# A change to a kernel

A Trainium2 kernel in raw Bass. Each change is traced through the code before it is run; then its result is given, and at the end why.

## The inputs

The reference program's inputs, by name, type and shape:

~~~text
x: float32 [2, 1024, 256]
ctx_1024: float32 [2, 64, 256]
L0_attn_W_in: float32 [256, 64]
L0_attn_b_in: float32 [64]
L0_attn_W_gate: float32 [256, 256]
L0_attn_b_gate: float32 [256]
L0_attn_W_out: float32 [256, 256]
L0_attn_b_out: float32 [256]
L0_attn_A: float32 [64, 64]
L0_attn_Bm: float32 [64, 64]
L0_attn_C: float32 [256, 64]
L0_attn_D: float32 [256, 64]
L0_xattn_Wq: float32 [256, 256]
L0_xattn_bq: float32 [256]
L0_xattn_Wk: float32 [256, 256]
L0_xattn_bk: float32 [256]
L0_xattn_Wv: float32 [256, 256]
L0_xattn_bv: float32 [256]
L0_xattn_Wo: float32 [256, 256]
L0_xattn_bo: float32 [256]
L0_ffn_Wr: float32 [256, 8]
L0_ffn_br: float32 [8]
L0_ffn_W_up: float32 [4, 256, 682]
L0_ffn_b_up: float32 [4, 682]
L0_ffn_W_down: float32 [8, 682, 256]
L0_ffn_b_down: float32 [8, 256]
~~~

## The kernel

This version passes the check below. Parts that the changes do not touch are left out, as marked.

~~~python
from contextlib import ExitStack
import concourse.bass as bass
from concourse import mybir
def decoder_block(
    nc, x, ctx, w_in, b_in, w_gate, b_gate, w_out, b_out, a_mat, b_mat, c_mat, d_mat,
    wq, bq, wk, bk, wv, bv, wo, bo, wr, br, w_up, b_up, w_down, b_down, out,
):
# ... lines 8 to 13 stand in the diff
    KC = D // P
    TOK = B * T
    L = 8
    CH = T // L
    NT = TOK // P
    NB = 4
    BLK = TOK // NB
    TPB = BLK // P
    NS = w_in.shape[1]
    SE = ctx.shape[1]
    DK = 16
    HD = D // DK
    PR = HD // 2
    E = wr.shape[1]
    TOP = TOK // E
    NG = w_up.shape[0]
    GS = E // NG
    F = w_up.shape[2]
    FC = -(-F // P)
    FP = FC * P
    FR = F - (FC - 1) * P
    assert 3 * FR + 2 == P
    RW = D + E
    EPS = 1e-5
    SCALE = DK ** -0.5
# ... lines 39 to 44 stand in the diff
    UNITS = range(LAG["z1"], NT + LAG["lg"] + 1)
    LEVELS = [1 << k for k in range(7)]
    SOFTMAX_AT = (slice(0, NT - TPB), slice(NT - TPB, NT))
    es = ExitStack()
    with es:
        def dram(name, shape):
            return nc.dram_tensor(name, shape, F32, kind="Internal").ap()
        routed = dram("routed_rows", (TOK, RW))
# ... lines 53 to 59 stand in the diff
            if at is None:
                at = top[0]
                top[0] += size
            assert at + size <= 229344, (name, at + size)
            t = nc.alloc_sbuf_tensor_at(name, shape, dt, offset=at)
            offset_of[name] = at
            end_of[name] = at + size
            return t
        offset_of, end_of = {}, {}
        ident = place("ident", [P, P], F32)
        ones_f = place("ones_f", [P, P], F32)
        ones_r = place("ones_r", [P, P], F32R)
        ones_b = place("ones_b", [P, P], BF16)
# ... lines 73 to 78 stand in the diff
        col_i = place("col_i", [P, P], I32)
        col_f = place("col_f", [P, P], F32)
        colm_i = place("colm_i", [P, P], I32)
        col7_f = place("col7_f", [P, P], F32)
        half_mask = place("half_mask", [P, 2], F32)
        mask_hi3 = place("mask_hi3", [P, 8], F32)
        mask_lo3 = place("mask_lo3", [P, 8], F32)
        mask_16 = place("mask_16", [P, 16], F32)
        steps = place("steps", [P, ROUNDS, 8], F32)
        first = place("first", [P, 2, 4], F32)
        low_count = place("low_count", [P, 3], BF16)
        reset_g = place("reset_g", [P, E, NT], BF16)
        reset_e = place("reset_e", [P, E * B, NT // B], BF16)
        tok_i = place("tok_i", [P, NT], I32)
        junk_m = place("junk_m", [P, 1], F32)
# ... lines 94 to 100 stand in the diff
        edge = place("edge", [P, 4], F32)
        row_f = place("row_f", [P, 1], F32)
        stack_low = place("stack_low", [P, 2], F32)
        stack_sign = place("stack_sign", [P, 2], F32)
        stack_one = place("stack_one", [P, 2], F32)
        b_in_c = place("b_in_c", [P, 1], F32)
        b_gate_c = place("b_gate_c", [P, KC], F32)
        bq_c = place("bq_c", [P, KC], F32)
        bk_c = place("bk_c", [P, KC], F32)
        bv_all = place("bv_all", [P, D], F32)
        br_all = place("br_all", [P, E], F32)
        b_up_c = place("b_up_c", [P, NG, FC], F32)
        wr_s = place("wr_s", [P, KC, 32], F32)
        LGT = place("LGT", [P, P], F32)
        bn6 = place("bn6", [P, 3 * NT, 6], F32)
# ... lines 116 to 189 left out
        idx = place("idx", [P, NT], I32)
# ... lines 191 to 195 left out
        OHH = place("OHH", [P, NT, 16, E], F16, offset_of["MH"])
        OHL = place("OHL", [P, NT, 16, E], F16, end_of["OHH"])
        OHT = place("OHT", [P, NT, 16, E], F16, end_of["OHL"])
        token_b = place("token_b", [P, NT, P], F16, end_of["OHT"])
# ... lines 200 to 208 left out
        row_id = place("row_id", [P, TOK], I32, offset_of["Y"])
# ... lines 210 to 217 left out
        bits = place("bits", [P, 2, P], I32)
# ... lines 219 to 221 left out
        junk = place("junk", [P, 2, P], BF16)
        junk_a = place("junk_a", [P, P], BF16)
        junk_n = place("junk_n", [P, 3], BF16)
        cand = place("cand", [P, ROUNDS + 1, 4], F32)
        follow = place("follow", [P, ROUNDS, 4], F32)
        over = place("over", [P, ROUNDS], F32)
        high_end = place("high_end", [P, 4], F32)
        cnt = place("cnt", [P, ROUNDS, 3], BF16)
        low_end = place("low_end", [P, 4], I32)
        thr_i = place("thr_i", [P, 1], I32)
        junk_f = place("junk_f", [P, 2, 72], F32)
        rt = place("rt", [P, E], F32)
        gt = place("gt", [P, E, NT], BF16)
        ge = place("ge", [P, E, NT], BF16)
# ... lines 236 to 246 stand in the diff
        assert top[0] <= end_of["ML"]
        bank = [es.enter_context(nc.psum_tensor(f"bank{k}", [P, 512], F32)) for k in range(8)]
        step_table = bank[7][:, 256:256 + 8 * ROUNDS].rearrange("p (r j) -> p r j", j=8)
        high_part = bank[7][:, 384:385].bitcast(I32)
        ident_e = bank[7][:, 392:392 + E]
        def sem(name):
            return es.enter_context(nc.semaphore(name))
        filled = [sem(f"filled{k}") for k in range(8)]
        moved = [sem(f"moved{k}") for k in range(8)]
        def live(g, stage):
            return 0 <= g - LAG[stage] < NT
        def batch_of(g, later):
            t = g - LAG["lg"] - later
            return t // TPB if 0 <= t < NT and t % TPB == TPB - 1 else None
# ... lines 261 to 365 left out
        product("pg", 4)
# ... lines 367 to 370 left out
        expert_steps = [("gt", 0)]
        for e in range(E):
# ... lines 373 to 375 left out
            if 0 < e < E - 1:
                expert_steps.append(("gt", e + 1))
            expert_steps.append(("up", e, 1))
            if e == 0:
                expert_steps.append(("gt", 1))
# ... lines 381 to 383 left out
        for step in expert_steps:
            if step[0] == "up":
                product(step, UP_BANKS[(step[1] * FPAIRS + step[2]) % len(UP_BANKS)])
            if step == ("gt", 0):
                product("first_rows", 3)
            if step[0] == "gt":
# ... lines 390 to 395 left out
        def bank_of(name):
            return bank[turn_of[name][0]]
        def wait_filled(eng, name):
            k, u = turn_of[name]
            eng.wait_ge(filled[k], u + 1)
        def wait_moved(eng, name):
            k, u = turn_of[name]
            eng.wait_ge(moved[k], u + 1)
# ... lines 404 to 409 left out
        def sem_filled(name):
            return filled[turn_of[name][0]]
        def sem_moved(name):
            return moved[turn_of[name][0]]
# ... lines 414 to 431 left out
            sem(n) for n in ("kf_made", "kh_made", "kl_made", "ks_in", "sel_made", "vb_made", "vb_init")]
        KS_IN = 16 * 3 * (PR // KC)
        ln_stats, ln_var, ln_pool, ln_scale = sem("ln_stats"), sem("ln_var"), sem("ln_pool"), sem("ln_scale")
        ln3_shift, ln1_out, ln2_out = sem("ln3_shift"), sem("ln1_out"), sem("ln2_out")
        ln2_out_dve = sem("ln2_out_dve")
        ln3_out, ln3_out_dve = sem("ln3_out"), sem("ln3_out_dve")
        step_made = sem("step_made")
        q_hi, qs_in = sem("q_hi"), [sem("qs_in0"), sem("qs_in1")]
        bo_added = sem("bo_added")
        rec_made = sem("rec_made")
        low_digit, sel_in, qm_made, qm_in = \
            sem("low_digit"), sem("sel_in"), sem("qm_made"), [sem("qm_in0"), sem("qm_in1")]
        nm_hi, nm_made = sem("nm_hi"), sem("nm_made")
        ath_made = sem("ath_made")
        lm_made, ex_made, s2_made, routed_made = [
# ... lines 447 to 454 stand in the diff
        wu_in, wd_in = [sem("wu_in0"), sem("wu_in1")], [sem("wd_in0"), sem("wd_in1")]
        wd_masked, wu_zero, stack_masks = sem("wd_masked"), sem("wu_zero"), sem("stack_masks")
        wu_hi, wu_lo_pool, wu_lo_dve = sem("wu_hi"), sem("wu_lo_pool"), sem("wu_lo_dve")
        wd_hi, wd_lo, wd_lo_dve = sem("wd_hi"), sem("wd_lo"), sem("wd_lo_dve")
        fth_made = sem("fth_made")
        mid_made, mh_made = sem("mid_made"), sem("mh_made")
        y_in = [sem(f"y_in{q}") for q in range(NT // 2)]
        y_out = sem("y_out")
        rows_ready, rows_made = sem("rows_ready"), sem("rows_made")
        outh_made = sem("outh_made")
        dve_step, act_step, pool_step = sem("dve_step"), sem("act_step"), sem("pool_step")
        def chain(eng, s):
            count = [0]
            def link(ins):
                count[0] += 1
                ins.then_inc(s, 1)
                eng.wait_ge(s, count[0])
# ... lines 472 to 476 left out
        def _(sp):
# ... lines 478 to 486 left out
            with nc.allow_non_contiguous_dma(reason="short bias columns"):
                sp.dma_start(b_gate_c[:], b_gate.rearrange("(c p) -> p c", p=P)).then_inc(bias1_in, 16)
                sp.dma_start(b_out_all[:], b_out.rearrange("(a n) -> a n", a=1).to_broadcast([P, D]))\
# ... lines 490 to 495 left out
                sp.dma_start(bv_all[:], bv.rearrange("(a n) -> a n", a=1).to_broadcast([P, D])).then_inc(kv_in, 16)
# ... lines 497 to 499 left out
            with nc.allow_non_contiguous_dma(reason="short bias columns"):
                sp.dma_start(bo_all[:], bo.rearrange("(a n) -> a n", a=1).to_broadcast([P, D]))\
                    .then_inc(bias2_in, 16)
                sp.dma_start(br_all[:], br.rearrange("(a n) -> a n", a=1).to_broadcast([P, E]))\
# ... lines 504 to 522 left out
            for n in range(NB):
# ... lines 524 to 539 left out
                sp.dma_start(QS[KQ:P, r, 2:PR, :].bitcast(F32),
                             NMT[0:32, r:r + 1, :].to_broadcast([32, PR - 2, BLK]).bitcast(F32))\
# ... lines 542 to 552 left out
            def load_down(e):
# ... lines 554 to 563 left out
                sp.dma_start(WDR[3 * FR:P, e % 2, FC - 1, :], b_down[e:e + 1, :].to_broadcast([2, D]))\
# ... lines 565 to 597 left out
        def _(pool):
# ... lines 599 to 601 left out
            pool.memset(ones_b[:], 1.0).then_inc(ones_made, 1)
            link(pool.memset(ident[:], 0.0))
            pool.affine_select(out=ident[:], in_=ident[:], compare_op=ALU.not_equal, fill=1.0,
# ... lines 605 to 607 left out
            pool.tensor_copy(mx_s[NS:P, NS:P], ident[NS:P, NS:P]).then_inc(mx_made, 1)
# ... lines 609 to 623 left out
            link(pool.memset(reset_g[:], 1.0))
            link(pool.memset(reset_g[:, :, 0:1], 0.0))
            link(pool.memset(reset_e[:], 1.0))
            link(pool.memset(reset_e[:, :, 0:1], 0.0))
# ... lines 628 to 647 left out
            link(pool.tensor_tensor(stack_low[:, 0:1], edge[:, 0:1], edge[:, 1:2], ALU.subtract))
            link(pool.tensor_tensor(stack_low[:, 1:2], edge[:, 1:2], edge[:, 2:3], ALU.subtract))
            link(pool.tensor_tensor(stack_low[:, 1:2], stack_low[:, 1:2], edge[:, 3:4], ALU.add))
            link(pool.tensor_scalar(stack_sign[:], stack_low[:], -2.0, 1.0, ALU.mult, ALU.add))
            pool.tensor_tensor(stack_sign[:, 0:1], stack_sign[:, 0:1], edge[:, 2:3], ALU.subtract)\
# ... lines 653 to 655 left out
            for n in range(NB):
                wait_filled(pool, ("xt", n, KC - 1))
                xs = X[:, TPB * n:TPB * (n + 1), 0:D]
                pool.tensor_tensor(xs, xs, b_out_all[:].unsqueeze(1).to_broadcast([P, TPB, D]), ALU.add)\
                    .then_inc(xb_added, 1)
            pool.wait_ge(head_masks, 1)
            for c in range(KC):
                wait_moved(pool, ("kt", c))
                for b in range(B):
                    pool.tensor_tensor(
                        KM[:, b, c], kt_s[:, c, b * SE:(b + 1) * SE].unsqueeze(1).to_broadcast([P, HD // KC, SE]),
                        mask_hi3[:].unsqueeze(2).to_broadcast([P, HD // KC, SE]), ALU.mult).then_inc(km_made, 1)
# ... lines 668 to 670 left out
            pool.tensor_tensor(kl_s[:], kf_s[:], kh_s[:].bitcast(F32), ALU.subtract).then_inc(kl_made, 1)
            pool.wait_ge(kl_made, 1)
            def scale(k, width=1, shifted=True):
                at = slice(k, k + width)
                pool.wait_ge(ln_var, k + width)
                link(pool.tensor_scalar(var_eps[:, at].unsqueeze(2), mean_var[:, at, 1:2], EPS, None, ALU.add))
# ... lines 677 to 679 left out
                if shifted:
                    pool.tensor_scalar(shift[:, k:k + 1], mean_var[:, k, 0:1], rstd[:, k:k + 1], -1.0,
                                       ALU.mult, ALU.mult).then_inc(ln_scale, 1)
            for g in UNITS:
# ... lines 684 to 686 left out
                if n is not None:
# ... lines 688 to 691 left out
                    pool.tensor_tensor(xs, xs, bo_all[:].unsqueeze(1).to_broadcast([P, TPB, D]), ALU.add)\
                        .then_inc(bo_added, 1)
                if live(g, "z2"):
# ... lines 695 to 697 left out
                    if t < BY_POOL:
                        pool.tensor_scalar(X[:, t, 0:D], X[:, t, 0:D], mean_var[:, k, 0:1], rstd[:, k:k + 1],
                                           ALU.subtract, ALU.mult).then_inc(ln2_out, 1)
            phase2_over(pool)
            pool.memset(WUR[:, :, :, F + 2 * FR:FP], 0.0).then_inc(wu_zero, 1)
            def up_low(g):
                pool.wait_ge(wu_hi, g + 1)
                pool.tensor_tensor(WUL[:, g % 2], WUR[:, g % 2], WUH[:, g % 2].bitcast(F32), ALU.subtract)\
                    .then_inc(wu_lo_pool, 1)
            def down_low(e):
# ... lines 708 to 711 left out
                pool.tensor_scalar(last, last, stack_low[:, 1:2], None, ALU.mult).then_inc(wd_masked, 1)
                pool.tensor_tensor(WDL[:, e % 3, 0:FC - 1], WDR[:, e % 2, 0:FC - 1],
                                   WDH[:, e % 3, 0:FC - 1].bitcast(F32), ALU.subtract)
                pool.wait_ge(wd_masked, e + 1)
                pool.tensor_tensor(WDL[:, e % 3, FC - 1], last, WDH[:, e % 3, FC - 1].bitcast(F32), ALU.add)\
# ... lines 717 to 730 left out
            for e in range(E - 1):
                if e:
                    pool.wait_ge(scattered[e - 1], 32)
                for h in range(2):
                    wait_moved(pool, ("dn", e, h))
                    pool.indirect_dma_start(
                        summed, bass.IndirectOffsetOnAxis(ap=idx[:, 2 * e + h:2 * e + h + 1].bitcast(U32), axis=0),
                        OUT[:, (2 * e + h) % 4, :], None, compute_op=ALU.add).then_inc(scattered[e], 16)
# ... lines 739 to 741 left out
        def _(act):
# ... lines 743 to 759 left out
            for n in range(NB):
# ... lines 761 to 769 left out
                act.activation(TW[:, n + 1, :], bank[5][0:NS, 0:NS], ACT.Copy).then_inc(moved[5], 1)
# ... lines 771 to 778 left out
            for i in range(L):
                if POWER_AT.get(i, 256) < 256:
                    m = POWER_AT[i]
                    wait_filled(act, ("tw", m))
                    act.activation(TW[:, 4 + i, :], bank[5][0:NS, 0:NS], ACT.Copy).then_inc(moved[5], 1)
                if i == 0:
                    act.wait_ge(bias1_in, 16 * 3)
                if i == 1:
                    wait_filled(act, "cd")
                    act.activation(cdt_s[:], bank[0][:, 0:D], ACT.Copy).then_inc(moved[0], 1)
                    wait_filled(act, "ctx")
                    for c in range(KC):
                        got = bank[1][:, c * P:(c + 1) * P].rearrange("p (b s) -> p b s", b=B)
                        last = act.activation(ctd_s[:, c], got.unsqueeze(2).to_broadcast([P, B, 2, SE]), ACT.Copy)
                    last.then_inc(moved[1], 1)
                if i == 4:
                    wait_filled(act, "w1")
                    act.activation(W1[:], bank[3][:, 0:D], ACT.Copy).then_inc(moved[3], 1)
# ... lines 797 to 801 left out
            for k in range(len(LEVELS)):
# ... lines 803 to 805 left out
                if k in KT_AT:
                    c = KT_AT[k]
                    wait_filled(act, ("kt", c))
                    act.activation(kt_s[:, c], bank[c][:, 0:B * SE], ACT.Identity, bias=bk_c[:, c:c + 1])\
                        .then_inc(moved[c], 1)
# ... lines 811 to 842 left out
            for g in UNITS:
                n = block_of(g, "x1t")
                if n is not None:
                    for c in range(KC):
# ... lines 847 to 850 left out
                        act.activation(X1[n][:, c], bank[c][:], ACT.Copy).then_inc(moved[c], 1)
# ... lines 852 to 855 left out
                for half in range(2):
# ... lines 857 to 859 left out
                    if half == 0 and block_of(g, "nmt") is not None:
# ... lines 861 to 870 left out
                        act.activation(QS[KQ:P, n % 2, 0, :], bank[0][0:32, :], ACT.Copy).then_inc(qm_made, 1)
                        act.activation(NMT[0:32, n % 2, :], bank[0][0:32, :], ACT.Copy).then_inc(moved[0], 1)
# ... lines 873 to 933 left out
            def tokens_spread(part):
                at = slice(part * NT // 2, (part + 1) * NT // 2)
                act.activation(token_b[:, at], token_f[:, at].unsqueeze(2).to_broadcast([P, NT // 2, P]), ACT.Copy)\
# ... lines 937 to 973 left out
            for step in expert_steps:
                e = step[1]
                if step[0] == "gt":
# ... lines 977 to 992 left out
            for h in range(2):
                wait_filled(act, ("dn", E - 1, h))
                act.activation(OUTH[:, h], bank[3 + h][:, 0:D], ACT.Copy, scale=XG[:, NT - 2 + h, D + E - 1:D + E])\
# ... lines 996 to 999 left out
        def _(pe):
            order = [0] * 8
            def turn(name):
# ... lines 1003 to 1005 left out
                if u:
                    pe.wait_ge(moved[k], u)
                return bank[k]
# ... lines 1009 to 1017 left out
            def keep_busy(b, n):
                for _ in range(n):
                    pe.matmul(bank[b][:, :], ones_b[:], ones_b[:].unsqueeze(1).to_broadcast([P, 4, P]),
                              start=True, stop=True)
            ALLP = slice(None)
            def power(m):
# ... lines 1024 to 1032 left out
                pe.matmul(o[0:NS, 0:width * NS], TW[:, l, :], rhs, start=True, stop=True).then_inc(filled[4], 1)
                if m < 256:
                    o = turn(("tw", m))
                    pe.matmul(o[0:NS, 0:NS], own, TW[:, l, :], start=True, stop=True).then_inc(filled[5], 1)
            def x_transposed(n):
                pe.wait_ge(x_in[n], 16)
                for c in range(KC):
                    o = turn(("xt", n, c))
                    for s in range(TPB):
                        last = pe.transpose(o[:, s * P:(s + 1) * P], X[:, TPB * n + s, c * P:(c + 1) * P], ident[:])
# ... lines 1043 to 1047 left out
            for n in range(NB):
                if n + 1 < NB:
                    x_transposed(n + 1)
                if n == 0:
                    pe.wait_ge(ab_in, 48)
                    o = turn("ab")
                    pe.transpose(o[0:NS, 0:P], ab_s[:, :], ident[:]).then_inc(filled[3], 1)
# ... lines 1055 to 1063 left out
            def scan_constants():
                pe.wait_ge(cd_in, 32)
                o = turn("cd")
                for c in range(KC):
                    last = pe.transpose(o[:, c * P:(c + 1) * P], cd_s[:, c, :], ident[:])
                last.then_inc(filled[0], 1)
                pe.wait_ge(kv_in, 80)
                o = turn("ctx")
                for c in range(KC):
                    last = pe.transpose(o[:, c * P:(c + 1) * P], ctx_s[:, c * P:(c + 1) * P], ident[:])
                last.then_inc(filled[1], 1)
            def output_weight():
# ... lines 1076 to 1078 left out
                pe.matmul(o[:, 0:D], mx_s[:], cdt_s[:], start=True, stop=True).then_inc(filled[3], 1)
# ... lines 1080 to 1109 left out
            for k, d in enumerate(LEVELS):
# ... lines 1111 to 1121 left out
                if k in KT_AT:
# ... lines 1123 to 1128 left out
                    last.then_inc(filled[m], 1)
                if k in V_AT:
# ... lines 1131 to 1135 left out
                    last.then_inc(filled[4 + b], 1)
# ... lines 1137 to 1169 left out
            def transposed(n):
                pe.wait_ge(ln1_out, TPB * (n + 1))
                for c in range(KC):
                    o = turn(("x1t", n, c))
                    for s in range(TPB):
                        last = pe.transpose(o[:, s * P:(s + 1) * P], X[:, TPB * n + s, c * P:(c + 1) * P], ident[:])
                    last.then_inc(filled[c], 1)
# ... lines 1177 to 1193 left out
            def maxima_transposed(n):
                pe.wait_ge(nm_made, TPB * (n + 1))
                o = turn(("nmt", n))
                for s in range(TPB):
                    last = pe.transpose(o[0:32, s * P:(s + 1) * P],
                                        NMS[:, n % 2, s].rearrange("p j l h -> p (j l h)").bitcast(F32), ident[:])
                last.then_inc(filled[0], 1)
# ... lines 1201 to 1226 left out
            def attention_transposed(t):
                wait_moved(pe, ("pv", t))
                o = turn(("att", t))
                for c in range(KC):
                    last = pe.transpose(o[:, c * P:(c + 1) * P], ATT[:, t % TPB, c * P:(c + 1) * P], ident[:])
# ... lines 1232 to 1238 left out
            def x2_transposed(t):
                pe.wait_ge(*((ln2_out, t + 1) if t < BY_POOL else (ln2_out_dve, t - BY_POOL + 1)))
                o = turn(("x2t", t))
                for c in range(KC):
                    last = pe.transpose(o[:, c * P:(c + 1) * P], X[:, t, c * P:(c + 1) * P], ident[:])
# ... lines 1244 to 1256 left out
            def logits_transposed(n):
                o = turn(("lgt", n))
                wait_moved(pe, ("lg", n))
                pe.transpose(o[:, 0:P], LGT[:], ident[:]).then_inc(sem_filled(("lgt", n)), 1)
# ... lines 1261 to 1297 left out
                if g - LAG["x2t"] == NT - 1:
                    logits(NB - 1, range(TPB - 1))
                if live(g, "x2t"):
                    x2_transposed(g - LAG["x2t"])
            pe.wait_ge(s2_made, 2)
            o = turn("st")
            pe.transpose(o[:, 0:P], S2[:].rearrange("p t e -> p (t e)"), ident[:]).then_inc(filled[0], 1)
            pe.wait_ge(masks_made, 1)
            for r in range(ROUNDS):
                o = turn(("tot", r))
                pe.matmul(o[:, 0:3], same_expert[:], low_count[:], start=True, stop=False)
                pe.wait_ge(cnt_act, r + 1)
                pe.wait_ge(cnt_made, r + 1)
                pe.matmul(o[:, 0:3], same_expert[:], cnt[:, r, :], start=False, stop=True)\
                    .then_inc(sem_filled(("tot", r)), 1)
# ... lines 1313 to 1332 stand in the diff
                    pe.wait_ge(onehot_made, 2 * t // NT + 1)
                last = pe.matmul(o[:, 0:P], OHH[:, t].rearrange("p s e -> p (s e)"),
                                 OHT[:, t].rearrange("p s e -> p (s e)"), start=(t == 0), stop=(t == NT - 1))
            last.then_inc(filled[6], 1)
            pe.wait_ge(lh_made, 1)
            o = turn("idx")
            pe.matmul(o[:, 0:16], lh[:].rearrange("p a l -> p (a l)"), mask_16[:], start=True, stop=True)\
                .then_inc(filled[7], 1)
            def tokens(e):
                if e == 0:
                    o = turn("first_rows")
                    pe.wait_ge(first_rows_in, 16)
                    for c in range(KC):
                        last = pe.transpose(o[:, c * P:(c + 1) * P], XG[:, 0, c * P:(c + 1) * P], ident[:])
                    last.then_inc(sem_filled("first_rows"), 1)
                o = turn(("gt", e))
                pe.wait_ge(gathered[e], 16 if e == 0 else 32)
                for c in range(KC):
                    for h in range(1 if e == 0 else 0, 2):
                        last = pe.transpose(o[:, (2 * c + h) * P:(2 * c + h + 1) * P],
                                            XG[:, 2 * e + h, c * P:(c + 1) * P], ident[:])
                last.then_inc(sem_filled(("gt", e)), 1)
            def up(e, p):
                g = e // GS
                if p == 0:
# ... lines 1358 to 1362 left out
                    else:
                        wait_moved(pe, ("gt", e))
                o = turn(("up", e, p))
                for i in range(2):
                    f = 2 * p + i
                    cols = slice(f * P, (f + 1) * P)
                    if (e, p, i) == (0, 0, 0):
                        for n, (w, x) in enumerate(((WUH, FTH), (WUL, FTH), (WUH, FTL))):
                            if x is FTL:
                                wait_moved(pe, "first_rows")
                                wait_moved(pe, ("gt", e))
# ... lines 1374 to 1381 left out
            def down(e):
                pe.wait_ge(wd_hi, e + 1)
                wait_down_low(pe, e)
                for h, p in ((0, 0), (1, 0), (0, 1), (0, 2), (1, 1), (1, 2)):
# ... lines 1386 to 1389 left out
                    for f in range(2 * p, 2 * p + 2):
# ... lines 1391 to 1394 left out
                        else:
                            pe.matmul(o[:, 0:D], ML[:, e % 4, f, cols], WDL[:, e % 3, f], start=False, stop=True)\
                                .then_inc(filled[3 + h], 1)
# ... lines 1398 to 1400 left out
            for kind, *at in expert_steps:
                {"gt": tokens, "up": up, "dn": down}[kind](*at)
# ... lines 1403 to 1406 left out
            for q in range(NT // 2):
                o = turn(("sum", q))
                for i in range(2):
# ... lines 1410 to 1415 left out
                    if q >= BY_PE:
                        if i == 0:
                            pe.wait_ge(y_in[q], 16)
                        last = pe.matmul(o[:, at], ident[:], Y[:, 2 * q + i, :], start=False, stop=True)
                last.then_inc(sem_filled(("sum", q)), 1)
        @block.vector
        def _(dve):
            link = chain(dve, dve_step)
            def low(w, src, n):
                dve.wait_ge(w_hi, n)
                dve.tensor_tensor(w[1][:], src[:], w[0][:].bitcast(F32), ALU.subtract).then_inc(w_lo, 1)
            low(WIN, win_s, 1)
            def x_low(n):
                for c in range(KC):
                    dve.wait_ge(xh_made, KC * n + c + 1)
                    dve.tensor_tensor(XL[:, n, c], bank_of(("xt", n, c))[:], XH[:, n, c].bitcast(F32), ALU.subtract)\
                        .then_inc(sem_moved(("xt", n, c)), 1)
            def head_rows():
                dve.wait_ge(pool_consts, 1)
                dve.tensor_scalar(pbits[:, 0:1], pidx[:], 4, 1, ALU.logical_shift_right, ALU.bitwise_and)
                dve.tensor_scalar(pbits[:, 1:2], pidx[:], 4, None, ALU.logical_shift_right)
# ... lines 1437 to 1444 left out
            dve.tensor_copy(mx_s[0:NS, :], bank[3][0:NS, 0:P]).then_inc(moved[3], 1)
            wait_moved(dve, "ab")
            dve.tensor_copy(TW[:, 0, :], mx_s[0:NS, 0:NS]).then_inc(tw1_made, 1)
            for n in range(NB):
# ... lines 1449 to 1453 left out
                wait_filled(dve, ("pw", m))
                width = m if m < L else 1
                to = PW[:, m + 1:2 * m + 1, :] if m < L else PB[:, 0:1, :]
                dve.tensor_copy(to, bank[4][0:NS, 0:width * NS].rearrange("p (k n) -> p k n", n=NS))\
                    .then_inc(moved[4], 1)
            low(WG, wg_s, 2)
            def masks(part):
                if part == 0:
                    for k, (sh, m) in ((2, (0, 7)), (4, (3, 7)), (5, (6, 1))):
                        dve.tensor_scalar(pbits[:, k:k + 1], pidx[:], sh, m, ALU.logical_shift_right,
                                          ALU.bitwise_and)
                    dve.tensor_scalar(colm_i[:], col_i[:], 7, None, ALU.bitwise_and)
                    dve.tensor_scalar(col8_i[:], col_i[:], 3, None, ALU.logical_shift_right)
                    link(dve.tensor_copy(pf[:, 6:7], pidx[:]))
                if part == 1:
# ... lines 1469 to 1474 stand in the diff
                                          ALU.add)
                    dve.tensor_scalar(pf[:, 1:2], pf[:, 2:3], 2.0, pf[:, 5:6], ALU.mult, ALU.add)
                    link(dve.tensor_copy(col7_f[:], colm_i[:]))
                if part == 2:
                    link(dve.tensor_copy(step_f[:], tok_i[:]))
                    for b in range(B):
                        at = slice(b * NT // B, (b + 1) * NT // B)
                        dve.tensor_scalar(token_f[:, at], step_f[:, at], chunk_start[:, b:b + 1], None, ALU.add)
                if part == 4:
                    dve.tensor_copy(digit_b[:], col8_i[:].rearrange("p (s e) -> p s e", e=E))
                    dve.tensor_scalar(mask_own[:], col_f[:, 0:E], pf[:, 2:3], None, ALU.is_equal)
                    dve.tensor_scalar(same_expert[:], col7_f[:], pf[:, 2:3], None, ALU.is_equal)
                    dve.tensor_scalar(before_b[:], col_f[:], pf[:, 6:7], None, ALU.is_gt)
                if part == 5:
                    dve.tensor_scalar(mask_lo3[:], col_f[:, 0:8], pf[:, 4:5], None, ALU.is_equal)
                    dve.tensor_scalar(mask_16[:], col_f[:, 0:16], pf[:, 1:2], None, ALU.is_equal)
                if part >= 6:
                    a, b, sh = ((1, 2, 2), (2, 4, 4), (4, 8, 8), (8, ROUNDS, 16))[part - 6]
                    link(dve.tensor_scalar(steps[:, a:b, :], steps[:, 0:b - a, :], 2.0 ** -sh, None, ALU.mult))
                if part == 9:
                    dve.tensor_scalar(junk_m[:], col_f[:, 0:1], 0.0, None, ALU.mult).then_inc(masks_made, 1)
# ... lines 1496 to 1499 left out
            for i in range(L):
# ... lines 1501 to 1505 left out
                if i in POWER_AT:
                    wait_filled(dve, ("pw", POWER_AT[i]))
                    dve.tensor_copy(PB[:, i, :], bank[4][0:NS, 0:NS]).then_inc(moved[4], 1)
                between_steps(i)
            for k, d in enumerate(LEVELS):
# ... lines 1511 to 1516 left out
                dve.tensor_tensor(HS[:, :, 1 + d:CH + 1], HS[:, :, 1 + d:CH + 1],
                                  bank_of(name)[0:NS, 0:B * (CH - d)].rearrange("p (b c) -> p b c", b=B), ALU.add)\
                    .then_inc(sem_moved(name), 1)
                if k in V_AT:
# ... lines 1521 to 1524 left out
                    got, bias = [w.rearrange("p (j h d) -> p j h d", j=PR, h=2) for w in (bank[4 + b][:, 0:D], bv_all[:])]
                    dve.tensor_tensor(VB[0:SE, b, :, 0, 0:DK], got[0:SE, :, 0, :], bias[0:SE, :, 0, :], ALU.add)\
                        .then_inc(vb_made, 1)
                    dve.tensor_tensor(VB[SE:P, b, :, 1, 0:DK], got[SE:P, :, 1, :], bias[SE:P, :, 1, :], ALU.add)\
                        .then_inc(moved[4 + b], 1)
            wait_moved(dve, ("carry", len(LEVELS) - 1))
            dve.tensor_copy(hu4[:, :, 0, :], HS[:, :, 0:CH]).then_inc(h_start, 1)
            for q in range(4):
# ... lines 1533 to 1537 left out
                dve.tensor_tensor(to, to, got, ALU.add).then_inc(sem_moved(name), 1)
            def gated(n):
                for c in range(KC):
                    wait_filled(dve, ("y", n, c))
                    wait_moved(dve, ("gate", 2 * n + c))
                    dve.tensor_tensor(G[:, n, c], bank_of(("y", n, c))[:], G[:, n, c], ALU.mult)\
# ... lines 1544 to 1546 left out
            def add(which, t, name):
# ... lines 1548 to 1551 left out
                dve.tensor_tensor(r, bank_of(name)[:, 0:D], r, ALU.add).then_inc(sem_moved(name), 1)
# ... lines 1553 to 1576 left out
            def maxima_low(t):
                dve.wait_ge(nm_hi, t + 1)
                ns = NMS[:, t // TPB % 2, t % TPB]
                dve.tensor_tensor(ns[:, :, 1, :], by_pair(t), ns[:, :, 0, :].bitcast(F32), ALU.subtract)\
                    .then_inc(nm_made, 1)
            def biased(n):
# ... lines 1583 to 1586 left out
                dve.tensor_tensor(lgt[:, TPB * n:TPB * n + TPB, :], got,
                                  br_all[:].unsqueeze(1).to_broadcast([P, TPB, E]), ALU.add)\
                    .then_inc(sem_moved(("lgt", n)), 1)
            LATE = NT - 3
            def second_normalise(t):
                k = norm_at[2, t]
                dve.wait_ge(ln_pool, k + 1)
                dve.tensor_scalar(X[:, t, 0:D], X[:, t, 0:D], mean_var[:, k, 0:1], rstd[:, k:k + 1],
                                  ALU.subtract, ALU.mult).then_inc(ln2_out_dve, 1)
            def largest(part):
# ... lines 1597 to 1599 left out
                dve.tensor_tensor(lm[:, at], lgt[:, at], mxl[:, at].unsqueeze(2).to_broadcast([P, at.stop - at.start, E]),
                                  ALU.subtract).then_inc(lm_made, 1)
            def probabilities(part):
                at = SOFTMAX_AT[part]
                dve.wait_ge(ex_made, part + 1)
                link(dve.tensor_reduce(sm[:, at], ex[:, at], AX.X, ALU.add))
                link(dve.reciprocal(rcp[:, at], sm[:, at]))
                dve.tensor_tensor(S2[:, at], ex[:, at], rcp[:, at].unsqueeze(2).to_broadcast([P, at.stop - at.start, E]),
                                  ALU.mult).then_inc(s2_made, 1)
            def weighted_sums(t):
                return bank_of(("pv", t))[:, 0:34 * PR].rearrange("p (h d) -> p h d", d=DK + 1)
            def inverse_sums(t):
                wait_filled(dve, ("pv", t))
                dve.reciprocal(REC[:, t % 2, :].unsqueeze(2), weighted_sums(t)[:, :, DK:DK + 1]).then_inc(rec_made, 1)
            def attended(t):
# ... lines 1615 to 1617 left out
                dve.tensor_tensor(ATT[:, t % TPB, :].rearrange("p (h d) -> p h d", d=DK), weighted_sums(t)[:, :, 0:DK],
                                  REC[:, t % 2, :].unsqueeze(2).to_broadcast([P, HD, DK]), ALU.mult)\
                    .then_inc(sem_moved(("pv", t)), 1)
            for g in UNITS:
                z1, mx, pv, z2 = [g - LAG[k] for k in ("z1", "mx", "pv", "z2")]
                if live(g, "z1"):
                    add(1, z1, ("z1", z1))
# ... lines 1625 to 1648 left out
                for c in range(KC):
                    n = block_of(g - c, "q")
                    if n is not None:
                        dve.wait_ge(q_hi, KC * n + c + 1)
                        dve.scalar_tensor_tensor(QL[:, n % 2, c], bank_of(("q", n, c))[:], bq_c[:, c:c + 1],
                                                 QH[:, n % 2, c].bitcast(F32), ALU.add, ALU.subtract)\
# ... lines 1655 to 1657 left out
                if live(g, "att"):
                    t = g - LAG["att"]
                    dve.wait_ge(ath_made, t + 1)
                    dve.tensor_tensor(ATL[:, t % 2].rearrange("p c k -> p (c k)"), bank_of(("att", t))[:, 0:D],
                                      ATH[:, t % 2].rearrange("p c k -> p (c k)").bitcast(F32), ALU.subtract)\
                        .then_inc(sem_moved(("att", t)), 1)
                if live(g, "z2"):
                    add(2, z2, ("z2", z2))
# ... lines 1666 to 1684 left out
            dve.tensor_copy(ident_e, ident[:, 0:E])
# ... lines 1686 to 1688 left out
            found = bank[0][:, 0:P].bitcast(I32)
            link(dve.tensor_scalar(bits[:, 0], found, 16, 16, ALU.logical_shift_right, ALU.logical_shift_left))
            dve.tensor_copy(HV[:], bits[:, 0]).then_inc(cand_made, 1)
            for r in range(ROUNDS):
                dve.wait_ge(cand_made, r + 1)
                values = HV if r < HIGH_ROUNDS else XV
                for j in range(2):
                    last = dve.tensor_scalar(junk[:, j, :], values[:], cand[:, r, j:j + 1], 0.0, ALU.is_ge,
                                             ALU.add, accum_out=cnt[:, r, j:j + 1])
                last.then_inc(cnt_made, 1)
                link(dve.tensor_tensor(follow[:, r], cand[:, r, :], step_table[:, r, 4:8], ALU.add))
                if r == 0:
                    dve.tensor_scalar(bits[:, 1], found, 0xFFFF, None, ALU.bitwise_and).then_inc(moved[0], 1)
# ... lines 1702 to 1706 left out
                if r > 1:
                    dve.tensor_copy(junk_f[:], bank[7][:, 256:328].unsqueeze(1).to_broadcast([P, 2, 72]))
                name = ("tot", r)
                wait_filled(dve, name)
                dve.tensor_scalar(junk_n[:], bank_of(name)[:, 0:3], TOP - 0.5, 0.0, ALU.is_ge, ALU.add,
# ... lines 1712 to 1715 left out
                last = dve.scalar_tensor_tensor(reached, step_table[:, r, 0:4], over[:, r:r + 1], follow[:, r],
                                                ALU.mult, ALU.add)
                if r + 1 == HIGH_ROUNDS:
                    link(last)
                    dve.wait_ge(rest_made, 1)
                    last = dve.scalar_tensor_tensor(XV[:], HV[:], high_end[:, 3:4], LV[:], ALU.subtract, ALU.add)
                last.then_inc(cand_made, 1)
            dve.wait_ge(cand_made, ROUNDS + 1)
            link(dve.tensor_tensor(thr_i[:], high_part, low_end[:, 3:4], ALU.bitwise_or))
            dve.tensor_scalar(rt[:], ident_e, thr_i[:].bitcast(F32), None, ALU.mult)\
                .then_inc(rt_made, 1)
            probs = S2[:].rearrange("p t e -> p e t")
            limit = bank[3][:, 0:E].unsqueeze(2).to_broadcast([P, E, NT])
            flat = lambda t: t[:].rearrange("p e t -> p (e t)")
            wait_filled(dve, "thr")
# ... lines 1731 to 1761 stand in the diff
                dve.tensor_tensor(flat3(OHT, b), flat3(OHL, b),
                                  token_b[:, b * h:(b + 1) * h].rearrange("p t s -> p (t s)"), ALU.mult)\
                    .then_inc(onehot_made, 1)
            wait_filled(dve, "ids")
            dve.tensor_tensor(ym[:], bank[6][:, 0:P].rearrange("p (s e) -> p s e", e=E),
                              mask_own[:].unsqueeze(1).to_broadcast([P, 16, E]), ALU.mult).then_inc(moved[6], 1)
            wait_moved(dve, "ids")
            link(dve.tensor_reduce(lk[:], ym[:], AX.X, ALU.add))
            dve.tensor_tensor(lh[:], lk[:].unsqueeze(1).to_broadcast([P, 8, 16]),
                              mask_lo3[:].unsqueeze(2).to_broadcast([P, 8, 16]), ALU.mult).then_inc(lh_made, 1)
            wait_filled(dve, "idx")
            dve.tensor_copy(idx[:], bank[7][:, 0:16]).then_inc(moved[7], 1)
            dve.wait_ge(stack_masks, 1)
            def experts_out(e):
                for h in range(2):
# ... lines 1777 to 1780 left out
                    dve.tensor_scalar(OUT[:, s % 4, :], bank[3 + h][:, 0:D], XG[:, s, D + e:D + e + 1], None,
                                      ALU.mult).then_inc(moved[3 + h], 1)
            def middle_low(e, p):
# ... lines 1784 to 1786 left out
                if p < FPAIRS - 1:
                    fs = slice(2 * p, 2 * p + 2)
                    dve.tensor_tensor(ML[:, e % 4, fs], mid, MH[:, e % 4, fs].bitcast(F32), ALU.subtract)\
                        .then_inc(sem_moved(("up", e, p)), 1)
                else:
                    dve.tensor_tensor(ML[:, e % 4, FC - 2], mid[:, 0], MH[:, e % 4, FC - 2].bitcast(F32), ALU.subtract)
                    dve.scalar_tensor_tensor(ML[:, e % 4, FC - 1], mid[:, 1], stack_low[:, 0:1],
                                             MH[:, e % 4, FC - 1].bitcast(F32), ALU.mult, ALU.add)\
                        .then_inc(sem_moved(("up", e, p)), 1)
            def down_low(e):
                dve.wait_ge(wd_hi, e + 1)
                dve.tensor_tensor(WDL[:, e % 3, 0:FC - 1], WDR[:, e % 2, 0:FC - 1],
                                  WDH[:, e % 3, 0:FC - 1].bitcast(F32), ALU.subtract)
                dve.scalar_tensor_tensor(WDL[:, e % 3, FC - 1], WDR[:, e % 2, FC - 1], stack_low[:, 1:2],
                                         WDH[:, e % 3, FC - 1].bitcast(F32), ALU.mult, ALU.add)\
                    .then_inc(wd_lo_dve, 1)
            for step in expert_steps:
                e = step[1]
                if step[0] == "gt":
                    got = bank_of(step)[:, :].rearrange("p (c n) -> p c n", c=KC)
                    if e == 0:
                        dve.wait_ge(fth_made, 1)
                        dve.tensor_tensor(FTL[:, 0, :, 0:P], bank_of("first_rows")[:, 0:TOP].rearrange("p (c n) -> p c n", c=KC),
                                          FTH[:, 0, :, 0:P].bitcast(F32), ALU.subtract).then_inc(sem_moved("first_rows"), 1)
                    dve.wait_ge(fth_made, e + 2)
                    at = slice(P if e == 0 else 0, TOP)
                    dve.tensor_tensor(FTL[:, e % 4, :, at], got[:, :, at], FTH[:, e % 4, :, at].bitcast(F32),
                                      ALU.subtract).then_inc(sem_moved(step), 1)
                if step[0] == "up":
# ... lines 1816 to 1818 left out
                    if step[2] == 2 and e % GS == 0 and e // GS + 1 < NG:
                        g = e // GS + 1
                        dve.wait_ge(wu_hi, g + 1)
                        dve.tensor_tensor(WUL[:, g % 2], WUR[:, g % 2], WUH[:, g % 2].bitcast(F32),
                                          ALU.subtract).then_inc(wu_lo_dve, 1)
# ... lines 1824 to 1831 left out
            for h in range(2):
                dve.wait_ge(outh_made, h + 1)
                dve.scalar_tensor_tensor(OUTL[:, h], bank[3 + h][:, 0:D], XG[:, NT - 2 + h, D + E - 1:D + E],
                                         OUTH[:, h].bitcast(F32), ALU.mult, ALU.subtract).then_inc(moved[3 + h], 1)
            def last_sum(q):
                if q < BY_PE:
# ... lines 1838 to 1840 left out
                    dve.tensor_tensor(r, bank_of(("sum", q))[:], r, ALU.add).then_inc(sem_moved(("sum", q)), 1)
# ... lines 1842 to 1855 left out
            def last_shift(group):
# ... lines 1857 to 1859 left out
                dve.scalar_tensor_tensor(shift[:, at].unsqueeze(2), mean_var[:, at, 0:1], -1.0,
                                         rstd[:, at].unsqueeze(2), ALU.mult, ALU.mult).then_inc(ln3_shift, 1)
            def last_normalise(group):
                t0, count = LAST_GROUPS[group]
                dve.wait_ge(ln_pool, 2 * NT + group + 1)
                for t in range(t0, t0 + count):
                    k = 2 * NT + t
                    dve.tensor_scalar(Y[:, t, :], added(t), mean_var[:, k, 0:1], rstd[:, k:k + 1],
                                      ALU.subtract, ALU.mult).then_inc(ln3_out_dve, 1)
# ... lines 1869 to 1896 left out
~~~

## The check

Each version is built for the chip and then run in the instruction-level simulator with its race detector on. The run must end, and the outputs must be finite and agree with the reference within bounds. A version can fail by a data race, a semaphore race, a deadlock, NaN or inf, wrong values, a read of memory that it has not written, or a refusal by the build. The simulator fills memory that was never written with NaN and refuses most reads of bytes that still belong to an earlier tile.

## Change 1, to the kernel above

~~~diff
--- before.py
+++ after.py
@@ -8,6 +8,7 @@
     F32, F32R, BF16 = mybir.dt.float32, mybir.dt.float32r, mybir.dt.bfloat16
     F16 = mybir.dt.float16
     I32, U32 = mybir.dt.int32, mybir.dt.uint32
+    I16 = mybir.dt.int16
     ALU, ACT, AX = mybir.AluOpType, mybir.ActivationFunctionType, mybir.AxisListType
     B, T, D = x.shape
     P = 128
@@ -39,6 +40,7 @@
     ROUNDS = 15
     HIGH_ROUNDS = 7
     KQ = 3 * 32
+    FAR = 4096
     LAG = {"z1": -5, "mx": 2, "nmt": 6, "sc": 7, "pv": 11, "att": 12, "z2": 13, "x2t": 15, "lg": 16}
     LOW_BY_DVE = 2
     BY_POOL = 8
@@ -53,7 +55,7 @@
         summed = dram("summed_rows", (TOK, D))
         top = [16512]
         def place(name, shape, dt, at=None):
-            size = 2 if dt in (BF16, F16) else 4
+            size = 2 if dt in (BF16, F16, I16) else 4
             for s in shape[1:]:
                 size *= s
             size = -(-size // 32) * 32
@@ -73,6 +75,7 @@
         ident_b = place("ident_b", [P, P], BF16)
         same_expert = place("same_expert", [P, P], BF16)
         before_b = place("before_b", [P, P], BF16)
+        taken_b = place("taken_b", [P, P], BF16)
         pidx = place("pidx", [P, 1], I32)
         pbits = place("pbits", [P, 8], I32)
         pf = place("pf", [P, 8], F32)
@@ -94,7 +97,7 @@
         step_f = place("step_f", [P, NT], F32)
         chunk_start = place("chunk_start", [P, B], F32)
         col8_i = place("col8_i", [P, P], I32)
-        digit_b = place("digit_b", [P, 16, E], F16)
+        digit_b = place("digit_b", [P, 16, E], I16)
         token_f = place("token_f", [P, NT], F32)
         warm = place("warm", [P, 1], F32)
         mask_own = place("mask_own", [P, E], F32)
@@ -236,11 +239,9 @@
         eq = place("eq", [P, E, NT], BF16)
         cig = place("cig", [P, E, NT], BF16)
         cie = place("cie", [P, E * B, NT // B], BF16)
-        cxg = place("cxg", [P, E, NT], BF16)
-        cxe = place("cxe", [P, E, NT], BF16)
-        sl = [place(f"sl{k}", [P, E, NT], F32) for k in range(5)]
-        sl_i = place("sl_i", [P, 3, E, NT], I32)
-        sl_f = place("sl_f", [P, 2, NT, E], F16)
+        slot_g = place("slot_g", [P, E, NT], F32)
+        slot = place("slot", [P, NT, E], I16)
+        digits = place("digits", [P, 2, NT, E], I16)
         ym = place("ym", [P, 16, E], F32)
         lk = place("lk", [P, 16], F32)
         lh = place("lh", [P, 8, 16], F32)
@@ -447,8 +448,8 @@
             sem(n) for n in ("lm_made", "ex_made", "s2_made", "routed_made")]
         routed_out, summed_out = sem("routed_out"), sem("summed_out")
         cand_made, cnt_act, rest_made = sem("cand_made"), sem("cnt_act"), sem("rest_made")
-        cnt_made, rt_made, prefix_in, slots_made, onehot_made, lh_made = [
-            sem(n) for n in ("cnt_made", "rt_made", "prefix_in", "slots_made", "onehot_made", "lh_made")]
+        cnt_made, rt_made, above_in, equal_in, digits_made, onehot_made, lh_made = [
+            sem(n) for n in ("cnt_made", "rt_made", "above_in", "equal_in", "digits_made", "onehot_made", "lh_made")]
         gathered = [sem(f"gathered{e}") for e in range(E)]
         first_rows_in = sem("first_rows_in")
         scattered = [sem(f"scattered{e}") for e in range(E)]
@@ -1313,20 +1314,23 @@
             pe.wait_ge(rt_made, 1)
             o = turn("thr")
             pe.matmul(o[:, 0:E], ones_f[:], rt[:], start=True, stop=True).then_inc(filled[3], 1)
-            pe.wait_ge(prefix_in, 1)
+            pe.wait_ge(above_in, 1)
             rows_g = cig[:, :, NT - 1:NT].to_broadcast([P, E, NT])
             rows_e = cie[:, :, NT // B - 1:NT // B].to_broadcast([P, E * B, NT // B])
             flat = lambda t: t[:].rearrange("p e t -> p (e t)")
             o = turn("pg")
             pe.matmul(o[:, 0:P], before_b[:], rows_g, start=True, stop=False)
-            pe.matmul(o[:, 0:P], ident_b[:], flat(cxg), start=False, stop=True).then_inc(filled[4], 1)
+            pe.matmul(o[:, 0:P], taken_b[:], flat(gt), start=False, stop=False)
+            pe.matmul(o[:, 0:P], ident_b[:], flat(cig), start=False, stop=True).then_inc(filled[4], 1)
             o = turn("pe")
-            pe.matmul(o[:, 0:P], before_b[:], rows_e, start=True, stop=False)
-            pe.matmul(o[:, 0:P], ident_b[:], flat(cxe), start=False, stop=False)
+            pe.matmul(o[:, 0:P], ones_b[:], rows_g, start=True, stop=False)
+            pe.matmul(o[:, 0:P], taken_b[:], flat(eq), start=False, stop=False)
+            pe.wait_ge(equal_in, 1)
+            pe.matmul(o[:, 0:P], before_b[:], rows_e, start=False, stop=False)
             second = o[:, 0:P].rearrange("p (e b j) -> p e b j", e=E, b=B)[:, :, 1, :]
             first_rows = cie[:].rearrange("p (e b) j -> p e b j", b=B)[:, :, 0, NT // B - 1:NT // B]
             pe.matmul(second, ones_b[:], first_rows.to_broadcast([P, E, NT // B]), start=False, stop=False)
-            pe.matmul(o[:, 0:P], ones_b[:], rows_g, start=False, stop=True).then_inc(filled[5], 1)
+            pe.matmul(o[:, 0:P], ident_b[:], flat(cie), start=False, stop=True).then_inc(filled[5], 1)
             o = turn("ids")
             for t in range(NT):
                 if t % (NT // 2) == 0:
@@ -1469,6 +1473,7 @@
                     dve.tensor_copy(pf[:, 2:3], pbits[:, 2:3])
                     dve.tensor_copy(pf[:, 4:6], pbits[:, 4:6])
                     link(dve.tensor_copy(ident_b[:], ident[:]))
+                    dve.tensor_scalar(taken_b[:], ident[:], -float(FAR), None, ALU.mult)
                 if part == 3:
                     for b in range(B):
                         dve.tensor_scalar(chunk_start[:, b:b + 1], pf[:, 6:7], float(L), float(b * T), ALU.mult,
@@ -1731,31 +1736,28 @@
             dve.tensor_tensor(gt[:], probs, limit, ALU.is_gt)
             dve.tensor_tensor(ge[:], probs, limit, ALU.is_ge).then_inc(moved[3], 1)
             wait_moved(dve, "thr")
-            dve.tensor_tensor(eq[:], ge[:], gt[:], ALU.subtract)
-            link(dve.tensor_tensor_scan(flat(cig), flat(reset_g), flat(gt), 0.0, ALU.mult, ALU.add))
-            link(dve.tensor_tensor_scan(flat(cie), flat(reset_e), flat(eq), 0.0, ALU.mult, ALU.add))
-            link(dve.tensor_tensor(cxg[:], cig[:], gt[:], ALU.subtract))
-            dve.tensor_tensor(flat(cxe), flat(cie), flat(eq), ALU.subtract).then_inc(prefix_in, 1)
-            dve.tensor_scalar(sl[2][:], ge[:], -4096.0, 4096.0, ALU.mult, ALU.add)
+            link(dve.tensor_tensor(eq[:], ge[:], gt[:], ALU.subtract))
+            dve.tensor_tensor_scan(flat(cig), flat(reset_g), flat(gt), 0.0, ALU.mult, ALU.add).then_inc(above_in, 1)
+            dve.tensor_tensor_scan(flat(cie), flat(reset_e), flat(eq), 0.0, ALU.mult, ALU.add).then_inc(equal_in, 1)
             wait_filled(dve, "pg")
-            dve.tensor_tensor(flat(sl[0]), bank[4][:, 0:P], flat(gt), ALU.mult).then_inc(moved[4], 1)
+            dve.tensor_scalar(flat(slot_g), bank[4][:, 0:P], FAR - 1.0, None, ALU.add).then_inc(moved[4], 1)
             wait_filled(dve, "pe")
-            dve.tensor_tensor(flat(sl[1]), bank[5][:, 0:P], flat(eq), ALU.mult).then_inc(moved[5], 1)
+            wait_moved(dve, "pg")
+            dve.scalar_tensor_tensor(slot[:].rearrange("p t e -> p e t"), bank[5][:, 0:P].rearrange("p (e t) -> p e t", e=E),
+                                     FAR - 1.0, slot_g[:], ALU.add, ALU.min).then_inc(moved[5], 1)
             wait_moved(dve, "pe")
-            link(dve.tensor_tensor(sl[3][:], sl[0][:], sl[1][:], ALU.add))
-            link(dve.tensor_tensor(sl_i[:, 0], sl[3][:], sl[2][:], ALU.add))
-            dve.tensor_scalar(sl_i[:, 1], sl_i[:, 0], 4, None, ALU.logical_shift_right)
-            link(dve.tensor_scalar(sl_i[:, 2], sl_i[:, 0], 15, None, ALU.bitwise_and))
-            dve.tensor_copy(sl_f[:], sl_i[:, 1:3].rearrange("p k e t -> p k t e")).then_inc(slots_made, 1)
-            dve.wait_ge(slots_made, 1)
+            dve.tensor_scalar(digits[:, 1], slot[:], 15, None, ALU.bitwise_and).then_inc(digits_made, 1)
+            dve.tensor_scalar(digits[:, 0], slot[:], 4, None, ALU.logical_shift_right).then_inc(digits_made, 1)
+            dve.wait_ge(digits_made, 1)
             h = NT // 2
             def one_hot(out, k, b):
                 at = slice(b * h, (b + 1) * h)
-                return dve.tensor_tensor(out[:, at], sl_f[:, k, at, :].unsqueeze(2).to_broadcast([P, h, 16, E]),
+                return dve.tensor_tensor(out[:, at], digits[:, k, at, :].unsqueeze(2).to_broadcast([P, h, 16, E]),
                                          digit_b[:].unsqueeze(1).to_broadcast([P, h, 16, E]), ALU.is_equal)
             flat3 = lambda t, b: t[:, b * h:(b + 1) * h].rearrange("p t s e -> p (t s e)")
             for b in range(B):
                 one_hot(OHL, 1, b).then_inc(low_digit, 1)
+                dve.wait_ge(digits_made, 2)
                 one_hot(OHH, 0, b)
                 dve.wait_ge(low_digit, b + 1)
                 dve.wait_ge(step_made, b + 1)
~~~

### Trace

1. The hunks, in order.
 - `I16` and `FAR = 4096` are added, and `place` sizes I16 at 2 bytes.
 - New constant `taken_b`, [P,P] BF16, 256 bytes per partition.
 - `digit_b` goes from F16 to I16, same bytes.
 - `cxg`, `cxe`, `sl`, `sl_i`, `sl_f` are removed. `slot_g` (F32), `slot` (I16) and `digits` (I16, 2 planes) are added.
 - `prefix_in` and `slots_made` are replaced by `above_in`, `equal_in`, `digits_made`.
 - PE: "pg" in bank 4 has three matmuls. "pe" in bank 5 has six, with a wait in the middle.
 - DVE: `taken_b` is written in `masks`, and the prefix, slot and digit code is rewritten.

2. Space. Late area: removed are `cxg` 256, `cxe` 256, `sl` 5 x 512 = 2560, `sl_i` 1536 and `sl_f` 512, in all 5120 bytes. Added are 512 + 256 + 512 = 1280. The area bounded by `assert top[0] <= end_of["ML"]` therefore shrinks by 3840 bytes. The constants grow by 256. The total against 229344 cannot be formed, since lines 116 to 189 are left out. `ym`, `lk`, `lh` move to lower offsets inside what the old scratch covered. `ym` is written only after `wait_filled(dve, "ids")`, which needs both `onehot_made` steps, so `digits` is dead by then.

3. Who writes `taken_b`, and is it visible to the PE? `dve.tensor_scalar(taken_b[:], ident[:], -float(FAR), None, ALU.mult)` has no increment. It reads the same `ident` as the linked copy just before it. The DVE later issues `junk_m ... .then_inc(masks_made, 1)` in part 9, and the PE does `pe.wait_ge(masks_made, 1)` before the "tot" loop. The Trainium skill (PSUM Buffer) calls the VectorE queue strict FIFO and says engine-attached updates fire on completion, so part 9's increment comes after the write. `same_expert` and `before_b` have the same route. -4096 is a power of two and exact in BF16.

4. Are `gt`, `eq` and `cig` ready for "pg" and the first part of "pe"? `ge` increments `moved[3]` and `wait_moved(dve, "thr")` follows, so `gt` is complete. `link(dve.tensor_tensor(eq[:], ...))` waits for `eq`. Then the `cig` scan carries `above_in`. The PE waits `above_in >= 1`, and only then reads `rows_g`, `flat(gt)` and `flat(cig)` for "pg", and `rows_g` and `flat(eq)` for "pe". All three are covered by one wait, since `eq` completed before the scan was issued.

5. `cie` is first read by `rows_e`, then by `first_rows` and `flat(cie)`. All three matmuls stand after `pe.wait_ge(equal_in, 1)`, and the scan of `cie` carries that increment. Does the DVE block before it? No: both scans are issued before `wait_filled(dve, "pg")`. "pg" needs only `above_in`. "pe" needs `equal_in`, and no cycle appears.

6. PSUM groups. "pg": start=True over columns 0:128, then two matmuls with start=False, all full width; the last has stop and increments `filled[4]` once. "pe": start=True over 128 columns, then four without start including the half-width `second`, then the full-width stop with `filled[5]`. One group is open in each bank. The DVE reads bank 4 after `filled[4]`, while the PE may write bank 5, a different bank. Each of `moved[4]` and `moved[5]` is still incremented once, so the turn counts hold.

7. Values of "pg". With `before_b[p, col] = col > p`, the first matmul sums the totals of lower partitions, call it A. Bank 4 is A - 4096*gt + cig. Adding `FAR - 1.0` for gt = 1 gives A + cig - 1. The old form was A + cig - gt, the same rank. For gt = 0 the result is A + cig + 4095, at least 4095.

8. Values of "pe". The sum is G (all above) + E_before + first-batch total in the second half + cie - 4096*eq. With +4095, eq = 1 gives the old rank and eq = 0 at least 4095. The columns of `flat(cie)` run (e b) j, which equals e t with t = b*NT/B + j, as `second` assumes. The counts in `cig` (at most 16) and `cie` (at most 8) are exact in BF16.

9. The minimum. gt = 1: eq = 0, so the minimum is the pg rank, below 256 for the selected tokens. eq = 1: the minimum is the pe rank. Neither: at least 4095, whose high digit is 4095 >> 4 = 255. `digit_b` is col >> 3, that is 0 to 15, so nothing matches. A tie past TOP gives a slot of 256 or more, high digit 16 or more, no match, as in the old code. Can int16 overflow? With TOK = 2048 (E = 8, TOP = 256) the largest value is about 4095 + 2048 = 6143, under 32767. Integers of this size are exact in fp32.

10. The instruction for `slot`: in0 is PSUM bank 5, in1 is `slot_g` in SBUF, the immediate is added and then `min` taken. One PSUM tensor input is allowed. The shapes are all [P, E, NT], and the output view `"p t e -> p e t"` writes the (t, e) layout. `slot_g` is read after `wait_moved(dve, "pg")`, so the same-engine read-after-write is ordered. This is needed, because the Trainium skill (VectorE: DVE Perf Modes) says DRAIN does not make it safe. The narrow output lands in SBUF, not PSUM, so the narrow-write rule does not apply.

11. Digits. `wait_moved(dve, "pe")` orders `slot`. `bitwise_and` 15 and `logical_shift_right` 4 run on I16 in and out with integer immediates. The Trainium skill (DVE scalar operands) describes raw-bit mode with uint16 streams zero-extended. It does not state int16 by name, yet every value is positive, so sign and zero extension agree. Residual doubt: a builder dtype check for these ops on I16.

12. `digits_made`: plane 1 increments to 1, plane 0 to 2. The wait for 1 precedes `OHL`, which reads plane 1. The wait for 2 precedes `OHH`, which reads plane 0. Can the second increment meet the first wait? Both come from one FIFO engine, so value 1 always means plane 1. At b = 1 the waits are already met. `OHL` is guarded by `low_digit` and `OHH` by `onehot_made` behind it.

13. `one_hot` now compares I16 with I16 and writes F16. Integer operands are converted to fp32, and values up to 384 compare exactly. The broadcast shapes [P, h, 16, E] are unchanged. `digit_b` is copied from `col8_i` in part 4, with `masks_made` far before its use; int32 to int16 of 0 to 15 is exact.

14. Removed names: no printed line still uses `prefix_in`, `slots_made`, `cxg`, `cxe` or the `sl` buffers. One more semaphore is created. The left-out lines are unchanged.

15. Weighing. The arithmetic reproduces the old ranks. What remains is 256 bytes of constants against an unseen total and the legality of int16 bit operations. The forecast is a pass.

Verdict before the run: it passes the check (chance of passing: 86 in 100).

### Result

The version passed the check.

## Why change 1 passed

A near version failed with a data race:

~~~text
RaceCondition: Single-core race (core 0)
READ(digits_213) without proper synchronization with prior op WRITE(digits_213) which is DVE instruction #436, but this READ is only synchronized with DVE instructions through #435.
Prior Instruction I-4511 : DVE TensorScalarPtr wait:S[dve_step]>=36 out=[dt.int16@digits_213_set:[[256, 128], [1, 128]]] in=[dt.int16@slot_212_set:[[128, 128], [1, 128]], 4] op0=AluOpType.logical_shift_right reverse0=False op1=AluOpType.bypass reverse1=False apply_transpose=False is_tensor_scalar_addr=False is_scalar_tensor_tensor=False is_tensor_tensor_scan=False negate_second_output=False 
[cut]
~~~

From that version to this one:

~~~diff
--- before.py
+++ after.py
@@ -449,6 +449,6 @@
         routed_out, summed_out = sem("routed_out"), sem("summed_out")
         cand_made, cnt_act, rest_made = sem("cand_made"), sem("cnt_act"), sem("rest_made")
-        cnt_made, rt_made, above_in, equal_in, onehot_made, lh_made = [
-            sem(n) for n in ("cnt_made", "rt_made", "above_in", "equal_in", "onehot_made", "lh_made")]
+        cnt_made, rt_made, above_in, equal_in, digits_made, onehot_made, lh_made = [
+            sem(n) for n in ("cnt_made", "rt_made", "above_in", "equal_in", "digits_made", "onehot_made", "lh_made")]
         gathered = [sem(f"gathered{e}") for e in range(E)]
         first_rows_in = sem("first_rows_in")
@@ -1747,6 +1747,7 @@
                                      FAR - 1.0, slot_g[:], ALU.add, ALU.min).then_inc(moved[5], 1)
             wait_moved(dve, "pe")
-            link(dve.tensor_scalar(digits[:, 1], slot[:], 15, None, ALU.bitwise_and))
-            dve.tensor_scalar(digits[:, 0], slot[:], 4, None, ALU.logical_shift_right)
+            dve.tensor_scalar(digits[:, 1], slot[:], 15, None, ALU.bitwise_and).then_inc(digits_made, 1)
+            dve.tensor_scalar(digits[:, 0], slot[:], 4, None, ALU.logical_shift_right).then_inc(digits_made, 1)
+            dve.wait_ge(digits_made, 1)
             h = NT // 2
             def one_hot(out, k, b):
@@ -1757,4 +1758,5 @@
             for b in range(B):
                 one_hot(OHL, 1, b).then_inc(low_digit, 1)
+                dve.wait_ge(digits_made, 2)
                 one_hot(OHH, 0, b)
                 dve.wait_ge(low_digit, b + 1)
~~~

The near version broke at the hand-over of `digits` between DVE instructions. `one_hot(OHL, 1, b)` reads plane 1 and `one_hot(OHH, 0, b)` reads plane 0. Here both digit writes raise `digits_made`. `dve.wait_ge(digits_made, 1)` covers plane 1, and `dve.wait_ge(digits_made, 2)` stands directly before the `OHH` read.

The near version linked only the `bitwise_and` write and left the `logical_shift_right` write without any increment. Its message names that write as DVE instruction #436 and says the read is synchronized only through #435, likely the linked plane 1 write. The message does not print the reader; likely it is the first `one_hot(OHH, 0, b)`. Waiting for the later `low_digit` would have come too late, since that wait follows the read.

The deciding rule comes from the message: queue order does not order a DVE write with a later DVE read; a wait or an explicit drain must cover the write. The VectorE page of the Trainium skill agrees that DRAIN does not make such a read safe, but it measured that one intervening DVE op removed the stale read. `OHL` intervenes here, so harm from the near version on a chip is unclear and not run.

The new ranks also hold: adding `FAR - 1.0` gives the old zero-based rank where `gt` (bank 4) or `eq` (bank 5) is 1, and at least 4095 where it is 0.

The trace in hindsight. The forecast was right. Step 12 decided it: value 1 means plane 1, value 2 means plane 0, and each wait precedes its read.

Step 1 is false in "six": "pe" in bank 5 has five matmuls.

Step 6 is false in "then four without start including the half-width `second`, then the full-width stop": four without start follow the first, and the stop is the fourth of them.

The 5120, 1280 and 3840 bytes recount correctly, as do 255 and 6143.

The pass settles, for the build and the simulator, the open doubts of steps 2 and 11: the 256 bytes of constants fit, and int16 bit operations are accepted. Step 2's total rested on left-out lines.

To carry over. When one DVE buffer has two planes written by separate instructions, match each plane's read to a wait that covers that plane's write, even on the same engine.
